# A change to a kernel

A Trainium2 kernel in raw Bass. Each change is traced through the code before it is run; then its result is given, and at the end why.

## The reference

~~~python
import numpy as np
import jax
import jax.numpy as jnp
def _softmax(x, axis=-1):
    return jax.nn.softmax(x, axis=axis)
def _gelu(x):
    return jax.nn.gelu(x, approximate=True)
def _silu(x):
    return jax.nn.silu(x)
def _sigmoid(x):
    return jax.nn.sigmoid(x)
def _layernorm(x, axis=-1, eps=1e-05):
    m = jnp.mean(x, axis=axis, keepdims=True)
    v = jnp.var(x, axis=axis, keepdims=True)
    return (x - m) / jnp.sqrt(v + eps)
def _scatter_add(tgt, idx, src, axis=0):
    return tgt.at[idx].add(src)
def _segment_sum(src, seg, n):
    return jax.ops.segment_sum(src, seg, n)
kernel_name = 'mk_adj_preln_d1_adj_r2_eeea70'
def setup_inputs(seed: int=0):
    np.random.seed(seed)
    _w = jnp.asarray
    def _rec_inputs():
        import jax
        import jax.numpy as jnp
        _gk = jax.random.key(seed)
        x = -0.0005207 + 1.001 * jax.random.normal(jax.random.fold_in(_gk, 1), (4096, 128), jnp.float32)
        _a = jax.random.bernoulli(jax.random.fold_in(_gk, 2), 0.00195312, (4096, 4096))
        adj = _a.astype(jnp.int32)
        return (x, adj)
    x, adj = _rec_inputs()
    def _L0_gnn_setup():
        import jax, jax.numpy as jnp
        import numpy as np
        ALPHA = 0.2
        MASK_VAL = -9000000000000000.0
        key = jax.random.key(seed)
        k1, k2, k3, k4 = jax.random.split(key, 4)
        N, Fin, Fout = (4096, 128, 128)
        h = jax.random.normal(k1, (N, Fin), dtype=jnp.float32)
        adj = jax.random.randint(k2, (N, N), 0, 2, dtype=jnp.int32)
        W = jax.random.normal(k3, (Fin, Fout), dtype=jnp.float32) * 0.06
        a = jax.random.normal(k4, (2 * Fout, 1), dtype=jnp.float32) * 0.06
        return {'h': h, 'adj': adj, 'W': W, 'a': a}
    _L0_gnn_all = _L0_gnn_setup()
    _L0_gnn_in = {k: v for k, v in _L0_gnn_all.items() if k in ('W', 'a')}
    del _L0_gnn_all
    return {'x': x, 'adj': adj, 'L0_gnn_W': _L0_gnn_in['W'], 'L0_gnn_a': _L0_gnn_in['a']}
def reference(x, adj, L0_gnn_W, L0_gnn_a):
    import jax
    import jax.numpy as jnp
    def _L0_gnn_ref(h, adj, W, a):
        import jax, jax.numpy as jnp
        import numpy as np
        ALPHA = 0.2
        MASK_VAL = -9000000000000000.0
        Fout = W.shape[1]
        Wh = h @ W
        a1, a2 = (a[:Fout, 0], a[Fout:, 0])
        e = (Wh @ a1)[:, None] + (Wh @ a2)[None, :]
        e = jnp.where(e > 0, e, ALPHA * e)
        e = jnp.where(adj > 0, e, MASK_VAL)
        attention = jax.nn.softmax(e, axis=1)
        h_prime = attention @ Wh
        return jax.nn.elu(h_prime)
    h = jnp.maximum(_layernorm(x, axis=-1), 0.0)
    x = x + _L0_gnn_ref(h, adj, L0_gnn_W, L0_gnn_a)
    return x
_drawn_inputs = setup_inputs
def setup_inputs(seed=0):
    import zlib
    import numpy as np
    out = dict(_drawn_inputs(seed))
    spreads = {}
    factors = {}
    for name, (base, spread) in spreads.items():
        noise = np.random.default_rng([zlib.crc32(name.encode()), seed]).standard_normal(out[name].shape)
        drawn = base * np.exp(spread * noise) if base else spread * noise
        out[name] = jnp.asarray(drawn.astype(out[name].dtype))
    for name, factor in factors.items():
        out[name] = (out[name] * factor).astype(out[name].dtype)
    return out
~~~

## The kernel

This version passes the check below. Parts that the changes do not touch are left out, as marked.

~~~python
from contextlib import ExitStack
import math
import concourse.bass as bass
from concourse import mybir
ALU = mybir.AluOpType
ACT = mybir.ActivationFunctionType
AX = mybir.AxisListType
F32 = mybir.dt.float32
F16 = mybir.dt.float16
BF16 = mybir.dt.bfloat16
I32 = mybir.dt.int32
U32 = mybir.dt.uint32
U8 = mybir.dt.uint8
P = 128
BT = 4
BLOCK = BT * P
CT = 2 * BT
CHUNK = CT * P
EPS = 1e-5
ALPHA = 0.2
B = 1.0 - ALPHA
LOG_WEIGHT = 7.5 * math.log(2.0)
LOG_VALUE = 10.0 * math.log(2.0)
SEED = 2.0 ** -50
WEIGHT_RANGE = (0.6, 60000.0)
VALUE_SQUARES = 60000.0 ** 2
VALUE_RMS = 4.0
MASKED = 9e15
RING = 4
WORDS = 4
PT = 3
def bass_graph_attention(nc: bass.Bass, x: bass.AP, adj: bass.AP, w: bass.AP, a: bass.AP, out: bass.AP):
    N, F = x.shape
    T = N // P
    NB = N // BLOCK
    G = NB // 2
    C = N // CHUNK
    U = NB
    V = F + 1
    W2 = F + 2
    VP = 160
    LO, HI = 0, 1
    BANKS = ((0, 3), (3, 6), (6, 8))
# ... lines 44 to 49 left out
    with ExitStack() as ctx:
        def sb(name, shape, dt):
            return ctx.enter_context(nc.sbuf_tensor(name, shape, dt))
        def ps(name, shape, dt):
            return ctx.enter_context(nc.psum_tensor(name, shape, dt))
        def sem(name):
            return ctx.enter_context(nc.semaphore(name))
        x_sb = sb("x_sb", [P, T, F], F32)
        raw = sb("raw", [P, RING, CT, BLOCK], I32)
        mask = sb("mask", [P, RING, CT, BLOCK], U8)
        words = sb("words", [P, WORDS, CHUNK], F32)
        g_row = sb("g_row", [P, N], F32)
        val = sb("val", [P, T, 2, VP], F16)
        wh_sb = sb("wh_sb", [P, T, W2], F32)
        h_t = sb("h_t", [P, 4, BLOCK], F32)
        hn = sb("hn", [P, 2, BT, F], F32)
        v32 = sb("v32", [P, 2, CT, F], F32)
# ... lines 67 to 89 left out
        dv = sb("dv", [P, T], F32)
        seed_row = sb("seed_row", [P, V], F32)
# ... lines 92 to 108 left out
        acc = ps("acc", [P, 4, 512], F32)
        mask_t = ps("mask_t", [P, 2, 2, 512], F32)
        aux = acc[:, 3, :]
# ... lines 112 to 116 left out
        def acc_tile(t):
            return acc[:, t // PT, (t % PT) * V:(t % PT + 1) * V]
        def acc_bank(k):
            t0, t1 = BANKS[k]
            return acc[:, k, 0:(t1 - t0) * V].rearrange("p (t v) -> p t v", v=V)
        def projected(bank, n):
            return bank[:, 0:n * W2].rearrange("p (t f) -> p t f", f=W2)
        def group(g):
            return slice(g * CT, (g + 1) * CT)
        def turned_bank(b):
            return mask_t[:, 1, b % 2, :]
        x_in = [sem(f"x_in{b}") for b in range(NB)]
        w_in = sem("w_in")
        raw_in = [[sem(f"raw_in{s}_{k}") for k in range(2)] for s in range(RING)]
        first_bytes = sem("first_bytes")
        act_bytes = sem("act_bytes")
# ... lines 133 to 138 left out
        consts = sem("consts")
# ... lines 140 to 145 left out
        hn_act = sem("hn_act")
# ... lines 147 to 152 left out
        ht_ready = sem("ht_ready")
        wh_ps = sem("wh_ps")
        wh_ready = sem("wh_ready")
        exps_ready = sem("exps_ready")
        word_ready = sem("word_ready")
        v32_first = sem("v32_first")
        v32_ready = sem("v32_ready")
        vh_ready = sem("vh_ready")
        vl_first = sem("vl_first")
        vl_ready = sem("vl_ready")
        z_ready = sem("z_ready")
        spread_ps = sem("spread_ps")
        grow_ready = sem("grow_ready")
        wh_sum = sem("wh_sum")
        mean_ps = sem("mean_ps")
        mean_ready = sem("mean_ready")
# ... lines 169 to 202 left out
        GEN_STEPS = 10
        OUT_DMAS = C - 1 + 4
        block = ctx.enter_context(nc.Block())
        def wait_bank(engine, c, k):
            if k < 2:
                engine.wait_ge(acc_done, 2 * c + k + 1)
            else:
                engine.wait_ge(words_free, U * BT * (c + 1))
        @block.sync
        def _(sp):
            def load_x(b):
                sp.dma_start(x_sb[:, b * BT:(b + 1) * BT, :], x_v[b]).then_inc(x_in[b], 16)
            def load_raw(n, k):
                sp.dma_start(raw[:, n % RING, k * BT:(k + 1) * BT], adj_v[n // U, k, n % U]).then_inc(raw_in[n % RING][k], 16)
            for b in range(4):
                load_x(b)
            load_raw(0, 0)
            for b in range(4, 6):
                load_x(b)
            load_raw(0, 1)
            for b in range(6, NB):
                load_x(b)
            for n in range(1, C * U):
                for k in range(2):
                    if n == RING and k == 0:
                        sp.wait_ge(first_bytes, 1)
                    elif n >= RING:
                        sp.wait_ge(act_bytes, 2 * (n - RING) + k)
                    load_raw(n, k)
            last = x_sb[:, (C - 1) * CT:C * CT]
            sp.wait_ge(last_res, 1)
            sp.dma_start(out_v[C - 1, :, 0, 0:3], last[:, 0:3]).then_inc(out_done, 16)
            sp.wait_ge(last_res, 2)
            sp.dma_start(out_v[C - 1, :, 0, 3:4], last[:, 3:4]).then_inc(out_done, 16)
            sp.dma_start(out_v[C - 1, :, 1, 0:2], last[:, 4:6]).then_inc(out_done, 16)
            sp.wait_ge(last_res, 3)
            sp.dma_start(out_v[C - 1, :, 1, 2:4], last[:, 6:8]).then_inc(out_done, 16)
            sp.wait_ge(general_ready, 1)
            with sp.If(sp.value_load(general[0:1, 0:1], min_val=0, max_val=1) > 0):
                sp.wait_ge(out_done, 16 * OUT_DMAS)
                with sp.Fori(0, NB) as b:
                    with sp.Fori(0, BT) as q:
                        sp.wait_ge(gen_res, b * BT + q + 1)
                        sp.nop(nofuse=True)
                        sp.dma_start(adj_rows, adj_rows_v[bass.ds(b, 1), :, bass.ds(q, 1)].rearrange("g p q j -> (g p q) j")
# ... lines 248 to 258 left out
        def _(pool):
            nc.gpsimd.memset(ident[:], 0.0).then_inc(ident_ready, 1)
            pool.wait_ge(ident_ready, 1)
            nc.gpsimd.affine_select(out=ident[:], in_=ident[:], compare_op=ALU.not_equal, fill=1.0, base=0,
                                    pattern=[[-1, P]], channel_multiplier=1).then_inc(ident_ready, 1)
            pool.wait_ge(ident_ready, 2)
            nc.gpsimd.tensor_copy(ident_b[:], ident[:]).then_inc(ident_ready, 1)
            nc.gpsimd.memset(ones[:], 1.0)
            nc.gpsimd.memset(seed_row[:], SEED).then_inc(consts, 1)
            pool.sem_inc(hp_ready, 1)
            def inverse_deviation(i, t0, t1):
                pool.wait_ge(var_ready, i + 1)
                nc.gpsimd.tensor_tensor(half_rstd[:, t0:t1], var4[:, t0:t1], minus_half[:, 0:t1 - t0], ALU.pow).then_inc(rstd_ready, 1)
            def centre(b):
                pool.wait_ge(mean_in, b // 2 + 2)
                pool.wait_ge(ht_ps, b - 1)
                for q in range(2, BT):
                    t = b * BT + q
                    last = nc.gpsimd.tensor_scalar(hn[:, b % 2, q], x_sb[:, t], -2.0, twice[:, t:t + 1], ALU.mult, ALU.add)
                last.then_inc(hn_pool, 1)
            def weigh(g):
                pool.wait_ge(z_ready, 2)
                if g == 2:
                    pool.wait_ge(vl_first, 2)
                if g == 3:
                    pool.wait_ge(vl_ready, 1)
                nc.gpsimd.tensor_tensor(v32[:, g % 2], wh_sb[:, group(g), 0:F],
                                        dv[:, group(g)].unsqueeze(2).broadcast_to([P, CT, F]), ALU.mult).then_inc(v32_ready, 1)
                pool.wait_ge(vh_ready, g + 2)
                nc.gpsimd.tensor_tensor(val[:, group(g), 1, 0:F], v32[:, g % 2], val[:, group(g), 0, 0:F], ALU.subtract
                                        ).then_inc(vl_ready, 1)
            inverse_deviation(0, 0, BT)
            inverse_deviation(1, BT, CT)
            for g in range(1, G):
                centre(2 * g)
                centre(2 * g + 1)
                inverse_deviation(g + 1, g * CT, (g + 1) * CT)
            for g in range(1, G):
                weigh(g)
            pool.wait_ge(vl_ready, G - 1)
            total = v32[:, 0]
            nc.gpsimd.tensor_tensor(total, wh_sb[:, group(0), 0:F], wh_sb[:, group(1), 0:F], ALU.add).then_inc(wh_sum, 1)
            for g in range(2, G):
                pool.wait_ge(wh_sum, g - 1)
                nc.gpsimd.tensor_tensor(total, total, wh_sb[:, group(g), 0:F], ALU.add).then_inc(wh_sum, 1)
            for i, n in enumerate((4, 2, 1)):
                pool.wait_ge(wh_sum, G - 1 + i)
                nc.gpsimd.tensor_tensor(total[:, 0:n], total[:, 0:n], total[:, n:2 * n], ALU.add).then_inc(wh_sum, 1)
            def tail(c):
                pool.wait_ge(rz_ready, c + 1)
                nc.gpsimd.tensor_tensor(hp[:], num[:, :, 0:F], rz[:].unsqueeze(2).broadcast_to([P, CT, F]), ALU.mult
                                        ).then_inc(hp_ready, 1)
                pool.wait_ge(hp_ready, c + 2)
                pool.nop(nofuse=True)
                nc.gpsimd.tensor_scalar(neg[:], hp[:], 0.0, None, ALU.min).then_inc(neg_ready, 1)
                pool.wait_ge(pos_ready, c + 1)
                nc.gpsimd.tensor_tensor(hp[:], hp[:], x_sb[:, group(c)], ALU.add).then_inc(sum_ready, 1)
                pool.wait_ge(res_ready, c + 1)
            pool.wait_ge(squares_ready, G)
# ... lines 318 to 333 left out
        def _(act):
# ... lines 335 to 338 left out
            def centre(b):
                act.wait_ge(mean_in, b + 1 if b < 2 else b // 2 + 2)
                if b >= 2:
                    act.wait_ge(ht_ps, b - 1)
                for q in range(2) if b >= 2 else range(2, BT):
                    t = b * BT + q
                    last = nc.scalar.activation(hn[:, b % 2, q], x_sb[:, t], ACT.Identity, scale=-2.0, bias=twice[:, t:t + 1])
                last.then_inc(hn_act, 1)
            def rectify(b):
                act.wait_ge(ht_ps, b + 1)
                if b >= 4:
                    act.wait_ge(wh_ps, 3 * (b // 2 - 2) + 3)
                nc.scalar.activation(h_t[:, b % 4], turned_bank(b), ACT.Relu, scale=-1.0).then_inc(ht_ready, 1)
            def exponentials(g0, g1):
                act.wait_ge(wh_ready, 3 * g1)
                tt = slice(g0 * CT, g1 * CT)
                f1, f2 = (wh_sb[:, tt, F + u] for u in range(2))
                for row, f, scale, bias in ((gq[:, 0, tt], f1, -B, log_weight), (gq[:, 1, tt], f2, B, log_weight),
                                            (dv[:, tt], f2, ALPHA, log_value)):
                    nc.scalar.activation(row, f, ACT.Exp, scale=scale, bias=bias[:, 0:1]).then_inc(exps_ready, 1)
            def high_values(g, t0, t1):
                if g == 0:
                    act.wait_ge(v32_first, t1 // BT)
                else:
                    act.wait_ge(v32_ready, g)
                nc.scalar.copy(val[:, g * CT + t0:g * CT + t1, 0, 0:F], v32[:, g % 2, t0:t1]).then_inc(vh_ready, 1)
            def to_bytes(c, u, k):
                n = c * U + u
                act.wait_ge(raw_in[u % RING][k], (2 * c + u // RING + 1) * 16)
                if n >= RING:
                    act.wait_ge(turned, n - RING + 1)
                nc.scalar.activation(mask[:, u % RING, k * BT:(k + 1) * BT], raw[:, u % RING, k * BT:(k + 1) * BT], ACT.Sigmoid,
                                     scale=64.0, bias=step_bias[:, 0:1]).then_inc(act_bytes, 1)
            def row_copy(g, k):
                act.wait_ge(spread_ps, 2 * g + k + 1)
                nc.scalar.copy(g_row[:, g * CHUNK + k * 512:g * CHUNK + (k + 1) * 512], mask_t[:, 0, k, :] if g == 0 else aux
                               ).then_inc(grow_ready, 1)
            def square(g):
                if g >= 1:
                    act.wait_ge(squares_ready, g)
                nc.scalar.activation(neg[:], val[:, group(g), 0, 0:F], ACT.Square, accum_out=squares[:, g:g + 1]
                                     ).then_inc(squares_ready, 1)
            centre(0)
            centre(1)
            act.wait_ge(wt_ps, 1)
            nc.scalar.copy(wa_t[:], aux[:, 0:W2]).then_inc(wt_ready, 1)
            rectify(0)
            act.wait_ge(wa_ps, 1)
            nc.scalar.copy(w_sb[:, F:W2], aux[:, F:W2]).then_inc(wa_ready, 1)
            rectify(1)
            centre(2)
# ... lines 390 to 392 left out
            rectify(3)
            row_copy(0, 0)
            row_copy(0, 1)
            high_values(0, 0, BT)
            to_bytes(0, 0, 1)
            centre(4)
            centre(5)
            rectify(4)
            rectify(5)
            high_values(0, BT, CT)
            centre(6)
            centre(7)
            to_bytes(0, 1, 0)
            rectify(6)
            rectify(7)
            to_bytes(0, 1, 1)
            exponentials(1, G)
            to_bytes(0, 2, 0)
            to_bytes(0, 2, 1)
            high_values(1, 0, CT)
            to_bytes(0, 3, 0)
            high_values(2, 0, CT)
            to_bytes(0, 3, 1)
            high_values(3, 0, CT)
            for i in range(2 * (G - 1)):
                row_copy(1 + i // 2, i % 2)
                to_bytes(0, 4 + i // 2, i % 2)
            to_bytes(0, 7, 0)
            to_bytes(0, 7, 1)
            act.wait_ge(vh_ready, 2 + G - 1)
            for g in range(G):
                square(g)
            def tail(c):
                act.wait_ge(neg_ready, c + 1)
                nc.scalar.activation(hp[:], hp[:], ACT.Relu).then_inc(pos_ready, 1)
                nc.scalar.activation(neg[:], neg[:], ACT.Exp).then_inc(ex_ready, 1)
            def store(c):
                act.wait_ge(res_ready, c + 1)
                act.dma_start(out_v[c].rearrange("p b q f -> p b (q f)"),
                              x_sb[:, group(c)].rearrange("p (b q) f -> p b (q f)", b=2)).then_inc(out_done, 16)
            for c in range(1, C):
                for u in range(6):
                    for k in range(2):
                        to_bytes(c, u, k)
                tail(c - 1)
# ... lines 438 to 465 left out
        def _(dve):
            links = [0]
            def link(ins):
                links[0] += 1
                ins.then_inc(dve_chain, 1)
                dve.wait_ge(dve_chain, links[0])
# ... lines 472 to 476 left out
            def row_halves(b):
                dve.wait_ge(x_in[b], 16)
                for t in range(b * BT, (b + 1) * BT):
                    last = nc.vector.bn_stats(stats[:, t, :], x_sb[:, t, :])
                return last
            def moments(i, t0, t1):
                tt = slice(t0, t1)
                nc.vector.tensor_tensor(twice[:, tt], stats[:, tt, 1], stats[:, tt, 4], ALU.add).then_inc(mean_in, 1)
                link(nc.vector.tensor_tensor(apart[:, tt], stats[:, tt, 1], stats[:, tt, 4], ALU.subtract))
                nc.vector.scalar_tensor_tensor(spread_sq[:, tt], stats[:, tt, 2], F * EPS, stats[:, tt, 5], ALU.add, ALU.add)
                link(nc.vector.tensor_tensor(apart[:, tt], apart[:, tt], apart[:, tt], ALU.mult))
                nc.vector.scalar_tensor_tensor(var4[:, tt], spread_sq[:, tt], 4.0 / F, apart[:, tt], ALU.mult, ALU.add
                                               ).then_inc(var_ready, 1)
            def centre(b):
                dve.wait_ge(mean_in, b + 1)
                for q in range(2):
                    t = b * BT + q
                    last = nc.vector.tensor_scalar(hn[:, b % 2, q], x_sb[:, t], -2.0, twice[:, t:t + 1], ALU.mult, ALU.add)
                last.then_inc(hn_dve, 1)
            def keep_projected(g, k):
                t0, t1 = BANKS[k]
                tt = slice(g * CT + t0, g * CT + t1)
                dve.wait_ge(wh_ps, 3 * g + k + 1)
                dve.wait_ge(rstd_ready, g + 2 if g else 1 + (t1 > BT))
                nc.vector.tensor_tensor(wh_sb[:, tt], projected(acc[:, k, :], t1 - t0),
                                        half_rstd[:, tt].unsqueeze(2).broadcast_to([P, t1 - t0, W2]), ALU.mult).then_inc(wh_ready, 1)
            def make_words(g0, g1, exps):
                tt = slice(g0 * CT, g1 * CT)
                dve.wait_ge(exps_ready, exps - 1)
                link(nc.vector.tensor_scalar(gq_hi[:, :, tt].bitcast(U32), gq[:, :, tt].bitcast(U32), 0xFFFFE000, None,
                                             ALU.bitwise_and))
                nc.vector.tensor_copy(gq_word_h[:, :, tt, HI], gq_hi[:, :, tt]).then_inc(word_ready, 1)
                nc.vector.tensor_tensor(gq_word_h[:, :, tt, LO], gq[:, :, tt], gq_hi[:, :, tt], ALU.subtract).then_inc(word_ready, 1)
            def split_weights_sums(g0, g1, exps):
                tt = slice(g0 * CT, g1 * CT)
                dve.wait_ge(exps_ready, exps)
                link(nc.vector.tensor_copy(val[:, tt, 0, F], dv[:, tt]))
                nc.vector.tensor_tensor(val[:, tt, 1, F], dv[:, tt], val[:, tt, 0, F], ALU.subtract).then_inc(z_ready, 1)
            def first_values(k):
                tt = slice(k * BT, (k + 1) * BT)
                dve.wait_ge(exps_ready, 3)
                nc.vector.tensor_tensor(v32[:, 0, tt], wh_sb[:, tt, 0:F], dv[:, tt].unsqueeze(2).broadcast_to([P, BT, F]), ALU.mult
                                        ).then_inc(v32_first, 1)
            def first_low_values(k):
                tt = slice(k * BT, (k + 1) * BT)
                dve.wait_ge(vh_ready, k + 1)
                nc.vector.tensor_tensor(val[:, tt, 1, 0:F], v32[:, 0, tt], val[:, tt, 0, 0:F], ALU.subtract).then_inc(vl_first, 1)
            def weights(c, u, q):
                n = c * U + u
                if q % 2 == 0:
                    if q == 0:
                        dve.wait_ge(turned, n + 1)
                if n >= 1:
                    dve.wait_ge(words_free, 4 * n + q - WORDS + 1)
                t = u * BT + q
                nc.vector.scalar_tensor_tensor(words[:, q], g_row[:, c * CHUNK:(c + 1) * CHUNK], gq_word[:, 1, t:t + 1],
                                               maskt_bytes[:, u % 2, q // 2, :, q % 2], ALU.max, ALU.mult).then_inc(words_ready, 1)
            def take_sums(c):
                dve.wait_ge(hp_ready, c + 1)
                for k, (t0, t1) in enumerate(BANKS):
                    wait_bank(dve, c, k)
                    nc.vector.tensor_tensor(num[:, t0:t1], acc_bank(k), seed_row[:].unsqueeze(1).broadcast_to([P, t1 - t0, V]), ALU.add
                                            ).then_inc(acc_free, 1)
                dve.wait_ge(acc_free, 3 * c + 3)
                nc.vector.reciprocal(rz[:], num[:, :, F]).then_inc(rz_ready, 1)
            def result(c):
                dve.wait_ge(ex_ready, c + 1)
                dve.wait_ge(sum_ready, c + 1)
                nc.vector.scalar_tensor_tensor(x_sb[:, group(c)], neg[:], -1.0, hp[:], ALU.add, ALU.add
                                               ).then_inc(res_ready, 1)
# ... lines 547 to 552 left out
            moments(2, CT, 2 * CT)
            for k in range(3):
                keep_projected(0, k)
            dve.wait_ge(raw_in[0][0], 16)
            nc.vector.tensor_scalar(mask[:, 0, 0:BT], raw[:, 0, 0:BT], 0, None, ALU.is_gt).then_inc(first_bytes, 1)
            make_words(0, 1, 3)
            first_values(0)
            split_weights_sums(0, 1, 3)
            row_halves(4)
            link(row_halves(5))
            moments(3, 2 * CT, 3 * CT)
            first_low_values(0)
            first_values(1)
            for k in range(3):
                keep_projected(1, k)
            row_halves(6)
            link(row_halves(7))
            moments(4, 3 * CT, 4 * CT)
            first_low_values(1)
            for k in range(3):
                keep_projected(2, k)
            dve.wait_ge(grow_ready, 2)
            weights(0, 0, 0)
            weights(0, 0, 1)
            for k in range(3):
                keep_projected(3, k)
            weights(0, 0, 2)
            weights(0, 0, 3)
            for u in range(1, U):
                for q in range(BT):
                    if (u, q) == (1, 2):
                        make_words(1, G, 6)
                        split_weights_sums(1, G, 6)
                        dve.wait_ge(word_ready, 4)
                    if (u, q) == (7, 2):
                        dve.wait_ge(mean_ps, 1)
                        dve.wait_ge(consts, 6)
                        nc.vector.tensor_scalar(seed_row[:, 0:F], aux[:, 0:F], SEED / N, None, ALU.mult).then_inc(mean_ready, 1)
                    weights(0, u, q)
            dve.wait_ge(mean_ready, 1)
            for c in range(1, C):
                dve.wait_ge(grow_ready, 2 * c + 2)
                for u in range(U):
                    for q in range(BT):
# ... lines 597 to 602 left out
            W = 2 * T
# ... lines 604 to 610 left out
            def last_result(k):
                t0, t1 = BANKS[k]
                dve.wait_ge(last_ex, k + 1)
                nc.vector.scalar_tensor_tensor(x_sb[:, last + t0:last + t1], neg[:, t0:t1], 1.0, hp[:, t0:t1], ALU.min, ALU.add
                                               ).then_inc(last_res, 1)
# ... lines 616 to 636 left out
            with dve.If(dve.value_load(general[0:1, 0:1], min_val=0, max_val=1) > 0):
# ... lines 638 to 640 left out
                with dve.Fori(0, T) as t:
                    step = [0]
                    def then(ins):
                        step[0] += 1
                        ins.then_inc(gen_step, 1)
                        dve.wait_ge(gen_step, t * GEN_STEPS + step[0])
# ... lines 647 to 657 left out
                    for half in range(2):
                        dve.wait_ge(gen_turned, 2 * t + half + 1)
                        nc.vector.tensor_copy(keep[:, half * N // 2:(half + 1) * N // 2].rearrange("p (b j) -> p b j", j=512),
                                              acc[:]).then_inc(gen_copied, 1)
                    dve.wait_ge(gen_exp, t + 1)
                    then(nc.vector.reciprocal(row_sum[:, 1:2], row_sum[:, 0:1]))
                    dve.wait_ge(gen_prod, t + 1)
                    then(nc.vector.tensor_scalar(hp_tile, mask_t[:, 1, 1, 0:F], row_sum[:, 1:2], None, ALU.mult))
                    nc.vector.tensor_scalar(neg_tile, hp_tile, 0.0, None, ALU.min).then_inc(gen_neg, 1)
                    then(nc.vector.tensor_scalar(pos_tile, hp_tile, 0.0, None, ALU.max))
                    then(nc.vector.tensor_tensor(pos_tile, pos_tile, x_tile, ALU.add))
# ... lines 669 to 672 left out
        def _(pe):
            pe.wait_ge(ident_ready, 3)
            pe.wait_ge(consts, 6)
            def turn_x(b):
                pe.wait_ge(hn_act, b + 1)
                if b < 2:
                    pe.wait_ge(hn_dve, b + 1)
                else:
                    pe.wait_ge(hn_pool, b - 1)
                    pe.wait_ge(ht_ready, b - 1)
                for q in range(BT):
                    last = nc.tensor.transpose(turned_bank(b)[:, q * P:(q + 1) * P], hn[:, b % 2, q], ident[:])
                last.then_inc(ht_ps, 1)
            def project(g, k):
                t0, t1 = BANKS[k]
                pe.wait_ge(ht_ready, 2 * g + 1 + (t1 > BT))
                if g >= 1:
                    pe.wait_ge(wh_ready, 3 * (g - 1) + k + 1)
                bank = projected(acc[:, k, :], PT)
                for t in range(t0, t1):
                    last = nc.tensor.matmul(bank[:, t - t0], h_t[:, (2 * g + t // BT) % 4, (t % BT) * P:(t % BT + 1) * P], w_sb[:],
                                            start=True, stop=True)
                last.then_inc(wh_ps, 1)
            def spread_words(g, k):
                pe.wait_ge(word_ready, 4 if g else 2)
                bank = mask_t[:, 0, k, :] if g == 0 else aux
                for q in range(BT):
                    t = g * CT + k * BT + q
                    last = nc.tensor.transpose(bank[:, q * P:(q + 1) * P], gq_word[:, 0, t:t + 1].broadcast_to([P, P]), ident[:])
                last.then_inc(spread_ps, 1)
            def turn(c, u):
                n = c * U + u
                pe.wait_ge(act_bytes, 2 * n + 1)
                if n >= 2:
                    pe.wait_ge(words_ready, 4 * (n - 1))
                for h in range(2):
                    for t in range(CT):
                        last = nc.tensor.transpose(maskt_pairs[:, u % 2, h, t * P:(t + 1) * P], mask_pairs[:, u % RING, t, :, h], ident_b[:])
                last.then_inc(turned, 1)
            def product(c, u, q):
                n = c * U + u
                first = (u, q) == (0, 0)
                pe.wait_ge(words_ready, 4 * n + q + 1)
                tile = u * BT + q
                for t in range(CT):
                    if first and t % PT == 0:
                        if c == 0:
                            pe.wait_ge(wh_ready, 3 * (G - 1) + t // PT + 1)
                        else:
                            pe.wait_ge(acc_free, 3 * (c - 1) + t // PT + 1)
                    high = words_h[:, q, t * P:(t + 1) * P, HI]
                    low = words_h[:, q, t * P:(t + 1) * P, LO]
                    nc.tensor.matmul(acc_tile(t), high, val[:, tile, 0, 0:V], start=first and t % PT == 0, stop=False, skip_group_check=True)
                    nc.tensor.matmul(acc_tile(t), high, val[:, tile, 1, 0:V], start=False, stop=False, skip_group_check=True)
                    last = nc.tensor.matmul(acc_tile(t), low, val[:, tile, 0, 0:V], start=False, stop=False, skip_group_check=True)
                    if (u, q) == (U - 1, BT - 1) and t in (2, 5):
                        last.then_inc(acc_done, 1)
                last.then_inc(words_free, 1)
# ... lines 731 to 744 left out
            def keep_awake(n):
                for _ in range(n):
                    nc.tensor.matmul(mask_t[:, 0, 0, :], ident_b[:], ident_b[:].unsqueeze(1).broadcast_to([P, BT, P]), start=True, stop=True)
# ... lines 748 to 750 left out
            nc.tensor.transpose(aux[:, 0:F], w_sb[:, 0:F], ident[:])
            nc.tensor.transpose(aux[:, F:W2], a_sb[:], ident[0:2, 0:2]).then_inc(wt_ps, 1)
            keep_awake(2)
            pe.wait_ge(wt_ready, 1)
            nc.tensor.matmul(aux[:, F:W2], wa_t[:, 0:F], wa_t[:, F:W2], start=True, stop=True).then_inc(wa_ps, 1)
            turn_x(1)
            pe.wait_ge(wa_ready, 1)
# ... lines 758 to 764 left out
            spread_words(0, 1)
            for k in range(3):
                project(1, k)
            turn_x(4)
            turn_x(5)
            pe.wait_ge(grow_ready, 2)
            pe.wait_ge(first_bytes, 1)
            turn(0, 0)
            for k in range(3):
                project(2, k)
            turn_x(6)
            turn_x(7)
            for k in range(3):
                project(3, k)
            for u in range(U):
                if u == 0:
                    pe.wait_ge(z_ready, 1)
                if u == 2:
                    pe.wait_ge(z_ready, 2)
                if u < 2:
                    pe.wait_ge(vl_first, u + 1)
                elif u % 2 == 0:
                    pe.wait_ge(vl_ready, u // 2)
                if u >= U // 2:
                    turn(0, u + 1)
                for q in range(BT):
                    product(0, u, q)
                    if q == 1 and u < U // 2:
                        if u == 0:
                            pe.wait_ge(ht_ready, NB)
                        turn(0, u + 1)
                    if u in (2, 3, 4) and q % 2 == 0:
                        i = 2 * (u - 2) + q // 2
                        if i >= 1:
                            pe.wait_ge(grow_ready, 2 + i)
                        spread_words(1 + i // 2, i % 2)
                    if (u, q) == (6, 3):
                        pe.wait_ge(grow_ready, 2 * G)
                        pe.wait_ge(wh_sum, G + 2)
                        nc.tensor.matmul(aux[:, 0:F], ones[:].broadcast_to([P, P]), v32[:, 0, 0], start=True, stop=True
                                         ).then_inc(mean_ps, 1)
            for c in range(1, C):
                for u in range(U):
# ... lines 808 to 813 left out
            pe.wait_ge(check_ready, 1)
            pe.wait_ge(mean_ready, 1)
            nc.tensor.matmul(aux[0:1, 0:2], ones[:], check[:], start=True, stop=True).then_inc(check_ps, 1)
            pe.wait_ge(general_ready, 1)
            with pe.If(pe.value_load(general[0:1, 0:1], min_val=0, max_val=1) > 0):
# ... lines 819 to 835 left out
_INS = ['x', 'adj', 'L0_gnn_W', 'L0_gnn_a']
_OUTS = [((4096, 128), 'float32')]
def kernel(**inputs):
# ... lines 839 to 844 left out
    for name in _INS:
        a = _np.ascontiguousarray(inputs[name])
        arrays[f"in_{name}_dram"] = a
        args.append(nc.dram_tensor(f"in_{name}_dram", a.shape, _mybir.dt.from_np(a.dtype), kind="ExternalInput").ap())
    for i, (shape, dtype) in enumerate(_OUTS):
        dt = _mybir.dt.from_np(_np.dtype(dtype))
        args.append(nc.dram_tensor(f"out_{i}_dram", shape, dt, kind="ExternalOutput").ap())
# ... lines 852 to 856 left out
~~~

## The check

Each version is built for the chip and then run in the instruction-level simulator with its race detector on. The run must end, and the outputs must be finite and agree with the reference within bounds. A version can fail by a data race, a semaphore race, a deadlock, NaN or inf, wrong values, a read of memory that it has not written, or a refusal by the build. The simulator fills memory that was never written with NaN and refuses most reads of bytes that still belong to an earlier tile.

## Change 1, to the kernel above

~~~diff
--- before.py
+++ after.py
@@ -124,7 +124,9 @@
         def group(g):
             return slice(g * CT, (g + 1) * CT)
         def turned_bank(b):
-            return mask_t[:, 1, b % 2, :]
+            return mask_t[:, 1, b % 2, :] if b < 6 else aux
+        def projected_bank(g, k):
+            return acc[:, k, :] if g < 3 else aux
         x_in = [sem(f"x_in{b}") for b in range(NB)]
         w_in = sem("w_in")
         raw_in = [[sem(f"raw_in{s}_{k}") for k in range(2)] for s in range(RING)]
@@ -158,6 +160,7 @@
         v32_first = sem("v32_first")
         v32_ready = sem("v32_ready")
         vh_ready = sem("vh_ready")
+        vh_first = sem("vh_first")
         vl_first = sem("vl_first")
         vl_ready = sem("vl_ready")
         z_ready = sem("z_ready")
@@ -216,18 +219,19 @@
                 sp.dma_start(raw[:, n % RING, k * BT:(k + 1) * BT], adj_v[n // U, k, n % U]).then_inc(raw_in[n % RING][k], 16)
             for b in range(4):
                 load_x(b)
-            load_raw(0, 0)
+            for k in range(2):
+                load_raw(0, k)
             for b in range(4, 6):
                 load_x(b)
-            load_raw(0, 1)
-            for b in range(6, NB):
-                load_x(b)
             for n in range(1, C * U):
+                if n == 2:
+                    for b in range(6, NB):
+                        load_x(b)
                 for k in range(2):
-                    if n == RING and k == 0:
-                        sp.wait_ge(first_bytes, 1)
-                    elif n >= RING:
-                        sp.wait_ge(act_bytes, 2 * (n - RING) + k)
+                    if n == RING:
+                        sp.wait_ge(first_bytes, k + 1)
+                    elif n > RING:
+                        sp.wait_ge(act_bytes, 2 * (n - RING) + k - 1)
                     load_raw(n, k)
             last = x_sb[:, (C - 1) * CT:C * CT]
             sp.wait_ge(last_res, 1)
@@ -272,30 +276,40 @@
             def centre(b):
                 pool.wait_ge(mean_in, b // 2 + 2)
                 pool.wait_ge(ht_ps, b - 1)
-                for q in range(2, BT):
+                for q in range(2 if b < 6 else 0, BT):
                     t = b * BT + q
                     last = nc.gpsimd.tensor_scalar(hn[:, b % 2, q], x_sb[:, t], -2.0, twice[:, t:t + 1], ALU.mult, ALU.add)
                 last.then_inc(hn_pool, 1)
-            def weigh(g):
-                pool.wait_ge(z_ready, 2)
-                if g == 2:
-                    pool.wait_ge(vl_first, 2)
-                if g == 3:
-                    pool.wait_ge(vl_ready, 1)
-                nc.gpsimd.tensor_tensor(v32[:, g % 2], wh_sb[:, group(g), 0:F],
-                                        dv[:, group(g)].unsqueeze(2).broadcast_to([P, CT, F]), ALU.mult).then_inc(v32_ready, 1)
-                pool.wait_ge(vh_ready, g + 2)
-                nc.gpsimd.tensor_tensor(val[:, group(g), 1, 0:F], v32[:, g % 2], val[:, group(g), 0, 0:F], ALU.subtract
-                                        ).then_inc(vl_ready, 1)
+            def values(b):
+                tt = slice(b * BT, (b + 1) * BT)
+                nc.gpsimd.tensor_tensor(v32[:, b % 2, 0:BT], wh_sb[:, tt, 0:F], dv[:, tt].unsqueeze(2).broadcast_to([P, BT, F]), ALU.mult
+                                        ).then_inc(v32_ready, 1)
+                pool.wait_ge(v32_ready, b)
+                nc.gpsimd.tensor_copy(val[:, tt, 0, 0:F], v32[:, b % 2, 0:BT]).then_inc(vh_ready, 1)
+                pool.wait_ge(vh_ready, b)
+                nc.gpsimd.tensor_tensor(val[:, tt, 1, 0:F], v32[:, b % 2, 0:BT], val[:, tt, 0, 0:F], ALU.subtract).then_inc(vl_ready, 1)
             inverse_deviation(0, 0, BT)
             inverse_deviation(1, BT, CT)
-            for g in range(1, G):
+            for g in (1, 2):
                 centre(2 * g)
                 centre(2 * g + 1)
                 inverse_deviation(g + 1, g * CT, (g + 1) * CT)
-            for g in range(1, G):
-                weigh(g)
-            pool.wait_ge(vl_ready, G - 1)
+                if g == 1:
+                    pool.wait_ge(z_ready, 1)
+                    pool.wait_ge(first_bytes, 2)
+                    values(1)
+            pool.wait_ge(z_ready, 2)
+            values(2)
+            values(3)
+            centre(6)
+            centre(7)
+            inverse_deviation(4, 3 * CT, 4 * CT)
+            values(4)
+            values(5)
+            pool.wait_ge(z_ready, 3)
+            values(6)
+            values(7)
+            pool.wait_ge(vl_ready, NB - 1)
             total = v32[:, 0]
             nc.gpsimd.tensor_tensor(total, wh_sb[:, group(0), 0:F], wh_sb[:, group(1), 0:F], ALU.add).then_inc(wh_sum, 1)
             for g in range(2, G):
@@ -356,12 +370,9 @@
                 for row, f, scale, bias in ((gq[:, 0, tt], f1, -B, log_weight), (gq[:, 1, tt], f2, B, log_weight),
                                             (dv[:, tt], f2, ALPHA, log_value)):
                     nc.scalar.activation(row, f, ACT.Exp, scale=scale, bias=bias[:, 0:1]).then_inc(exps_ready, 1)
-            def high_values(g, t0, t1):
-                if g == 0:
-                    act.wait_ge(v32_first, t1 // BT)
-                else:
-                    act.wait_ge(v32_ready, g)
-                nc.scalar.copy(val[:, g * CT + t0:g * CT + t1, 0, 0:F], v32[:, g % 2, t0:t1]).then_inc(vh_ready, 1)
+            def first_high_values():
+                act.wait_ge(v32_first, 1)
+                nc.scalar.copy(val[:, 0:BT, 0, 0:F], v32[:, 0, 0:BT]).then_inc(vh_first, 1)
             def to_bytes(c, u, k):
                 n = c * U + u
                 act.wait_ge(raw_in[u % RING][k], (2 * c + u // RING + 1) * 16)
@@ -393,33 +404,35 @@
             rectify(3)
             row_copy(0, 0)
             row_copy(0, 1)
-            high_values(0, 0, BT)
-            to_bytes(0, 0, 1)
+            first_high_values()
+            to_bytes(0, 1, 0)
             centre(4)
             centre(5)
             rectify(4)
             rectify(5)
-            high_values(0, BT, CT)
-            centre(6)
-            centre(7)
-            to_bytes(0, 1, 0)
+            to_bytes(0, 1, 1)
+            exponentials(1, G - 1)
+            for u in (2, 3):
+                for k in range(2):
+                    to_bytes(0, u, k)
+            to_bytes(0, 4, 0)
             rectify(6)
+            to_bytes(0, 4, 1)
             rectify(7)
-            to_bytes(0, 1, 1)
-            exponentials(1, G)
-            to_bytes(0, 2, 0)
-            to_bytes(0, 2, 1)
-            high_values(1, 0, CT)
-            to_bytes(0, 3, 0)
-            high_values(2, 0, CT)
-            to_bytes(0, 3, 1)
-            high_values(3, 0, CT)
-            for i in range(2 * (G - 1)):
-                row_copy(1 + i // 2, i % 2)
-                to_bytes(0, 4 + i // 2, i % 2)
-            to_bytes(0, 7, 0)
-            to_bytes(0, 7, 1)
-            act.wait_ge(vh_ready, 2 + G - 1)
+            for u in (5, 6):
+                for k in range(2):
+                    to_bytes(0, u, k)
+            exponentials(G - 1, G)
+            for k in range(2):
+                to_bytes(0, 7, k)
+            for g in (1, 2):
+                for k in range(2):
+                    row_copy(g, k)
+            for k in range(2):
+                to_bytes(1, 0, k)
+            for k in range(2):
+                row_copy(3, k)
+            act.wait_ge(vh_ready, NB - 1)
             for g in range(G):
                 square(g)
             def tail(c):
@@ -431,7 +444,7 @@
                 act.dma_start(out_v[c].rearrange("p b q f -> p b (q f)"),
                               x_sb[:, group(c)].rearrange("p (b q) f -> p b (q f)", b=2)).then_inc(out_done, 16)
             for c in range(1, C):
-                for u in range(6):
+                for u in range(1 if c == 1 else 0, 6):
                     for k in range(2):
                         to_bytes(c, u, k)
                 tail(c - 1)
@@ -498,7 +511,7 @@
                 tt = slice(g * CT + t0, g * CT + t1)
                 dve.wait_ge(wh_ps, 3 * g + k + 1)
                 dve.wait_ge(rstd_ready, g + 2 if g else 1 + (t1 > BT))
-                nc.vector.tensor_tensor(wh_sb[:, tt], projected(acc[:, k, :], t1 - t0),
+                nc.vector.tensor_tensor(wh_sb[:, tt], projected(projected_bank(g, k), t1 - t0),
                                         half_rstd[:, tt].unsqueeze(2).broadcast_to([P, t1 - t0, W2]), ALU.mult).then_inc(wh_ready, 1)
             def make_words(g0, g1, exps):
                 tt = slice(g0 * CT, g1 * CT)
@@ -512,15 +525,13 @@
                 dve.wait_ge(exps_ready, exps)
                 link(nc.vector.tensor_copy(val[:, tt, 0, F], dv[:, tt]))
                 nc.vector.tensor_tensor(val[:, tt, 1, F], dv[:, tt], val[:, tt, 0, F], ALU.subtract).then_inc(z_ready, 1)
-            def first_values(k):
-                tt = slice(k * BT, (k + 1) * BT)
+            def first_values():
                 dve.wait_ge(exps_ready, 3)
-                nc.vector.tensor_tensor(v32[:, 0, tt], wh_sb[:, tt, 0:F], dv[:, tt].unsqueeze(2).broadcast_to([P, BT, F]), ALU.mult
+                nc.vector.tensor_tensor(v32[:, 0, 0:BT], wh_sb[:, 0:BT, 0:F], dv[:, 0:BT].unsqueeze(2).broadcast_to([P, BT, F]), ALU.mult
                                         ).then_inc(v32_first, 1)
-            def first_low_values(k):
-                tt = slice(k * BT, (k + 1) * BT)
-                dve.wait_ge(vh_ready, k + 1)
-                nc.vector.tensor_tensor(val[:, tt, 1, 0:F], v32[:, 0, tt], val[:, tt, 0, 0:F], ALU.subtract).then_inc(vl_first, 1)
+            def first_low_values():
+                dve.wait_ge(vh_first, 1)
+                nc.vector.tensor_tensor(val[:, 0:BT, 1, 0:F], v32[:, 0, 0:BT], val[:, 0:BT, 0, 0:F], ALU.subtract).then_inc(vl_first, 1)
             def weights(c, u, q):
                 n = c * U + u
                 if q % 2 == 0:
@@ -553,42 +564,45 @@
             moments(2, CT, 2 * CT)
             for k in range(3):
                 keep_projected(0, k)
-            dve.wait_ge(raw_in[0][0], 16)
-            nc.vector.tensor_scalar(mask[:, 0, 0:BT], raw[:, 0, 0:BT], 0, None, ALU.is_gt).then_inc(first_bytes, 1)
-            make_words(0, 1, 3)
-            first_values(0)
+            for k in range(2):
+                dve.wait_ge(raw_in[0][k], 16)
+                nc.vector.tensor_scalar(mask[:, 0, k * BT:(k + 1) * BT], raw[:, 0, k * BT:(k + 1) * BT], 0, None, ALU.is_gt
+                                        ).then_inc(first_bytes, 1)
+                if k == 0:
+                    make_words(0, 1, 3)
+            first_values()
             split_weights_sums(0, 1, 3)
             row_halves(4)
             link(row_halves(5))
             moments(3, 2 * CT, 3 * CT)
-            first_low_values(0)
-            first_values(1)
+            first_low_values()
             for k in range(3):
                 keep_projected(1, k)
-            row_halves(6)
-            link(row_halves(7))
-            moments(4, 3 * CT, 4 * CT)
-            first_low_values(1)
+            dve.wait_ge(grow_ready, 2)
+            weights(0, 0, 0)
             for k in range(3):
                 keep_projected(2, k)
-            dve.wait_ge(grow_ready, 2)
-            weights(0, 0, 0)
-            weights(0, 0, 1)
-            for k in range(3):
-                keep_projected(3, k)
-            weights(0, 0, 2)
-            weights(0, 0, 3)
-            for u in range(1, U):
-                for q in range(BT):
-                    if (u, q) == (1, 2):
-                        make_words(1, G, 6)
-                        split_weights_sums(1, G, 6)
-                        dve.wait_ge(word_ready, 4)
-                    if (u, q) == (7, 2):
-                        dve.wait_ge(mean_ps, 1)
-                        dve.wait_ge(consts, 6)
-                        nc.vector.tensor_scalar(seed_row[:, 0:F], aux[:, 0:F], SEED / N, None, ALU.mult).then_inc(mean_ready, 1)
-                    weights(0, u, q)
+            for w in range(1, U * BT):
+                u, q = w // BT, w % BT
+                weights(0, u, q)
+                if w == 4:
+                    make_words(1, G - 1, 6)
+                    split_weights_sums(1, G - 1, 6)
+                    dve.wait_ge(word_ready, 4)
+                if w in (5, 7):
+                    last = row_halves(6 + (w - 5) // 2)
+                if w == 7:
+                    link(last)
+                    moments(4, 3 * CT, 4 * CT)
+                if w in (16, 18, 20):
+                    keep_projected(3, (w - 16) // 2)
+                if w == 23:
+                    make_words(G - 1, G, 9)
+                    split_weights_sums(G - 1, G, 9)
+                    dve.wait_ge(word_ready, 6)
+            dve.wait_ge(mean_ps, 1)
+            dve.wait_ge(consts, 6)
+            nc.vector.tensor_scalar(seed_row[:, 0:F], aux[:, 0:F], SEED / N, None, ALU.mult).then_inc(mean_ready, 1)
             dve.wait_ge(mean_ready, 1)
             for c in range(1, C):
                 dve.wait_ge(grow_ready, 2 * c + 2)
@@ -674,27 +688,31 @@
             pe.wait_ge(ident_ready, 3)
             pe.wait_ge(consts, 6)
             def turn_x(b):
-                pe.wait_ge(hn_act, b + 1)
                 if b < 2:
                     pe.wait_ge(hn_dve, b + 1)
                 else:
                     pe.wait_ge(hn_pool, b - 1)
-                    pe.wait_ge(ht_ready, b - 1)
+                if b < 6:
+                    pe.wait_ge(hn_act, b + 1)
+                if b >= 2:
+                    pe.wait_ge(ht_ready, b - 1 if b < 6 else b)
                 for q in range(BT):
                     last = nc.tensor.transpose(turned_bank(b)[:, q * P:(q + 1) * P], hn[:, b % 2, q], ident[:])
                 last.then_inc(ht_ps, 1)
             def project(g, k):
                 t0, t1 = BANKS[k]
                 pe.wait_ge(ht_ready, 2 * g + 1 + (t1 > BT))
-                if g >= 1:
+                if g in (1, 2):
                     pe.wait_ge(wh_ready, 3 * (g - 1) + k + 1)
-                bank = projected(acc[:, k, :], PT)
+                if g == 3 and k >= 1:
+                    pe.wait_ge(wh_ready, 3 * g + k)
+                bank = projected(projected_bank(g, k), PT)
                 for t in range(t0, t1):
                     last = nc.tensor.matmul(bank[:, t - t0], h_t[:, (2 * g + t // BT) % 4, (t % BT) * P:(t % BT + 1) * P], w_sb[:],
                                             start=True, stop=True)
                 last.then_inc(wh_ps, 1)
             def spread_words(g, k):
-                pe.wait_ge(word_ready, 4 if g else 2)
+                pe.wait_ge(word_ready, (2, 4, 4, 6)[g])
                 bank = mask_t[:, 0, k, :] if g == 0 else aux
                 for q in range(BT):
                     t = g * CT + k * BT + q
@@ -702,7 +720,10 @@
                 last.then_inc(spread_ps, 1)
             def turn(c, u):
                 n = c * U + u
-                pe.wait_ge(act_bytes, 2 * n + 1)
+                if n:
+                    pe.wait_ge(act_bytes, 2 * n)
+                else:
+                    pe.wait_ge(first_bytes, 2)
                 if n >= 2:
                     pe.wait_ge(words_ready, 4 * (n - 1))
                 for h in range(2):
@@ -717,7 +738,7 @@
                 for t in range(CT):
                     if first and t % PT == 0:
                         if c == 0:
-                            pe.wait_ge(wh_ready, 3 * (G - 1) + t // PT + 1)
+                            pe.wait_ge(wh_ready, 3 * (G - 2) + t // PT + 1)
                         else:
                             pe.wait_ge(acc_free, 3 * (c - 1) + t // PT + 1)
                     high = words_h[:, q, t * P:(t + 1) * P, HI]
@@ -765,40 +786,42 @@
             spread_words(0, 1)
             for k in range(3):
                 project(1, k)
+            pe.wait_ge(grow_ready, 2)
+            turn(0, 0)
             turn_x(4)
             turn_x(5)
-            pe.wait_ge(grow_ready, 2)
-            pe.wait_ge(first_bytes, 1)
-            turn(0, 0)
             for k in range(3):
                 project(2, k)
-            turn_x(6)
-            turn_x(7)
-            for k in range(3):
-                project(3, k)
             for u in range(U):
+                if u % 2 == 0:
+                    pe.wait_ge(z_ready, (0, 2, 2, 3)[u // 2] or 1)
                 if u == 0:
-                    pe.wait_ge(z_ready, 1)
-                if u == 2:
-                    pe.wait_ge(z_ready, 2)
-                if u < 2:
-                    pe.wait_ge(vl_first, u + 1)
-                elif u % 2 == 0:
-                    pe.wait_ge(vl_ready, u // 2)
+                    pe.wait_ge(vl_first, 1)
+                else:
+                    pe.wait_ge(vl_ready, u)
                 if u >= U // 2:
                     turn(0, u + 1)
                 for q in range(BT):
                     product(0, u, q)
+                    w = u * BT + q
                     if q == 1 and u < U // 2:
                         if u == 0:
-                            pe.wait_ge(ht_ready, NB)
+                            pe.wait_ge(ht_ready, 6)
                         turn(0, u + 1)
-                    if u in (2, 3, 4) and q % 2 == 0:
-                        i = 2 * (u - 2) + q // 2
-                        if i >= 1:
+                    if w == 9:
+                        turn_x(6)
+                    if w == 11:
+                        turn_x(7)
+                    if w in (13, 15, 17):
+                        project(3, (w - 13) // 2)
+                    if w in (19, 20, 21, 22, 25, 27):
+                        i = (19, 20, 21, 22, 25, 27).index(w)
+                        if i == 0:
+                            pe.wait_ge(wh_ready, 3 * G)
+                        else:
                             pe.wait_ge(grow_ready, 2 + i)
                         spread_words(1 + i // 2, i % 2)
-                    if (u, q) == (6, 3):
+                    if w == 29:
                         pe.wait_ge(grow_ready, 2 * G)
                         pe.wait_ge(wh_sum, G + 2)
                         nc.tensor.matmul(aux[:, 0:F], ones[:].broadcast_to([P, P]), v32[:, 0, 0], start=True, stop=True
~~~

### Trace

1. Hunks in order.
- `turned_bank(b)`: b = 6, 7 move from `mask_t[:, 1, ...]` to `aux` (acc bank 3). New `projected_bank(g, k)`: g = 3 uses `aux`.
- New semaphore `vh_first`.
- SP: x loads 6, 7 come after raw loads 0 and 1; the `first_bytes` and `act_bytes` counts change.
- Pool: `centre(6)` and `centre(7)` take all four tiles; `values(1..7)` replaces `weigh`, on `v32[:, b % 2, 0:BT]`.
- ACT: the high-value copies shrink to `first_high_values`; `to_bytes`, `rectify`, `exponentials` and `row_copy` are reordered.
- DVE: both halves of byte block 0; the group 3 work moves inside the `w` loop; the seed update goes last.
- PE: new waits in `turn_x`, `project`, `spread_words` and `turn`; `turn_x(6)`, `turn_x(7)` and `project(3, k)` move inside the product loop.

2. Raw ring and byte counts. ACT no longer converts block 0, so `act_bytes` reaches 1 at (0,1,0) and 2n when block n is complete. SP at n = 5 waits for 1 + k, which is block 1 half k; n = 8 waits for 7 + k, block 4. At n = 4 it waits `first_bytes` k+1, after the DVE read of that half. `turn` waits `2 * n`, and for n = 0 `first_bytes` 2. For n = 8 the 16th increment is to_bytes(1,0,1), and the c = 1 loop then starts at u = 1. The counts agree.

3. Does `values` overwrite `v32` too early? `values(2)` reuses slot 0 after `first_low_values`. That instruction raises `vl_first`, PE waits for it before product 0, `words_free` 1 admits DVE weights 4, and `z_ready` 2 follows. Pool waits `z_ready` 2, so the chain closes. `values(3)` reuses slot 1 after `values(1)`: the wait `vh_ready` 2 in `values(2)` is on a later Pool instruction, and each core works on its own partitions in order, so this closes too. Each `values(b)` waits for counts b, and only Pool raises `v32_ready` and `vh_ready` now. The copy of tiles 0..3 uses `vh_first`.

4. Words and exponentials. `make_words(1, G-1, 6)` after w = 4 covers tiles 8..23 and `make_words(G-1, G, 9)` after w = 23 covers 24..31, each before first use. `exponentials(1, 3)` waits `wh_ready` 9 and `exponentials(3, 4)` waits 12. These match three increments per group.

5. Is there a cycle? At w = 9, `turn_x(6)` needs `hn_pool` 5. Pool `centre(6)` needs `mean_in` 5, raised by DVE after weights 7, which needs `words_free` 4. PE has issued products 0..9 by then. At w = 15, `project(3, 1)` needs `wh_ready` 10, from DVE after weights 16, which needs `turned` 5 (turn(0,4) at w = 13) and `words_free` 13. At w = 19, `wh_ready` 12 needs weights 20: `turned` 6, `words_free` 17. At u = 7, turn(0,8) needs `act_bytes` 16; ACT reaches it after row copies of groups 1 and 2, whose spreads ran at w = 19..22. `row_copy(3, k)` comes later and is fed at w = 25 and 27. No cycle appears.

6. `mask_t` banks. turn(0,0) writes the half that `spread_words(0, k)` used, after `grow_ready` 2. turn(0,1) comes after `ht_ready` 6, and x blocks 0..5 are the only ones left in `mask_t[:, 1]`. That closes.

7. Now `aux`, which holds several things in turn. `turn_x(6)` at w = 9 writes it; `rectify(6)` reads it. `turn_x(7)` at w = 11 waits `ht_ready` 7 (`b - 1 if b < 6 else b`), so `rectify(6)` is over. `rectify(7)` must then read `aux` and raise `ht_ready` to 8.

8. What holds `project(3, 0)` until that read is done? Its wait is `pe.wait_ge(ht_ready, 2 * g + 1 + (t1 > BT))`. With BANKS[0] = (0, 3), t1 = 3 is not above 4, so the value is 7, already met at `turn_x(7)`. The line `if g == 3 and k >= 1` gives k = 0 no further wait, and `if g in (1, 2)` skips g = 3. It then writes columns 0..389 of `aux` by matmul. Its operand is h_t slot (6 + 0) % 4 = 2, which `rectify(6)` wrote, so the operand demands nothing of `rectify(7)`.

9. Could a wait between w = 11 and w = 13 cover it indirectly? At u = 3, `vl_ready` 3 comes from `values(3)`, ahead of `centre(6)` on Pool. Products 12 and 13 wait `words_ready` 13 and 14; those weights need `turned` 4 and earlier `words_free`. turn(0,4) at w = 13 waits `act_bytes` 8 and `words_ready` 12. The ACT order is to_bytes(0,4,0), rectify(6), to_bytes(0,4,1), rectify(7); the eighth increment is to_bytes(0,4,1), just ahead of `rectify(7)`. Nothing PE has waited for comes from ACT after `rectify(7)`.

10. Thus PE may write acc bank 3 while ACT is reading it, or before. The 16 transposes of turn(0,4) take time, yet they order nothing across engines. The Trainium skill's PSUM page says any TensorE write and ScalarE read in one bank and quadrant at once is a collision, with no stall by the hardware. The first ordering wait is `project(3, 1)`, with `ht_ready` 8, two products later.

11. The remaining uses of `aux` in the c = 0 loop: `project(3, 1)` and `project(3, 2)` wait `wh_ready` 10 and 11; spreads from w = 19 wait `wh_ready` 12, then successive `grow_ready`; the mean matmul waits `grow_ready` 8 and `wh_sum` 6. The DVE seed update waits `mean_ps`. All are ordered. Left-out lines (ACT 438-465, PE 808-813) lie after this point.

12. Forecast: the counts and the interleaving hold, and no deadlock is found. The one fault is `project(3, 0)` overwriting `aux` with `ht_ready` only at 7 while `rectify(7)` still reads it. It is unordered on every schedule, so the race detector should report a PE write against an ACT read before values are compared.

Verdict before the run: it fails with a data race (chance of passing: 7 in 100).

### Result

The version failed with a data race.

~~~text
PsumBankConflict: PSUM bank conflict (core 0): PE WRITE(acc) and the earlier Activation READ(acc) both use PSUM bank 3, partitions 0-31, and nothing orders them: the earlier instruction is Activation instruction #42 and engine PE is only synchronized with Activation instructions through #41.
Prior Instruction I-472 : ACT Activation wait:S[wh_ps]>=6 out=[dt.float32@h_t_set+1536:[[2048, 128], [1, 512]]] in=[dt.float32@acc_set+1536:[[2048, 128], [1, 512]], 0, -1, 0] func=ActivationFunctionType.Relu  update:S[ht_ready]++1
Current Instruction I-1943 :  PE Matmult wait:S[ht_ready]>=7 out=[dt.float32@acc_set+1536:[[2048, 128], [1, 130]]] in=[dt.float32@w_sb_set:[[130, 128], [1, 130]], dt.float32@h_t_set+1024:[[2048, 128], [1, 128]]] start_tensor_calc=True stop_tensor_calc=True tile_size=(128, 128) tile_position=(0, 0) 
~~~

## Trying a fix

Step 8 already found this fault. I-1943 is `project(3, 0)` writing acc bank 3 after `ht_ready` >= 7; I-472, Activation instruction #42, is `rectify(7)`, which still reads that bank and raises `ht_ready` to 8. The repair must make the first group 3 projection wait for 8.

~~~diff
--- before.py
+++ after.py
@@ -702,5 +702,5 @@
             def project(g, k):
                 t0, t1 = BANKS[k]
-                pe.wait_ge(ht_ready, 2 * g + 1 + (t1 > BT))
+                pe.wait_ge(ht_ready, 2 * g + 1 + (t1 > BT or g == 3))
                 if g in (1, 2):
                     pe.wait_ge(wh_ready, 3 * (g - 1) + k + 1)
~~~

For group 3 every bank now waits for `ht_ready` 8, so `rectify(7)` has read `aux` before `project(3, 0)` writes it. `rectify(7)` needs `ht_ps` 8, issued at w = 11, `wh_ps` 6, and the byte conversions of block 4, which need `turned` 1; none depends on the blocked projection, so no cycle arises. Groups 0 to 2 keep their counts. The main risk is a second fault that the first one hid, perhaps in left-out lines. Chance of passing: 86 in 100.

The patched version passed the check.

The run confirms that the new count orders the pair and that no fault hidden behind it fails the check; the patched version was not run on a chip. The patch cures the fault and adds order only at `project(3, 0)`, since banks 1 and 2 of group 3 already waited for 8. It gives up the overlap of that projection with `rectify(7)`; PE's later instructions queue behind the wait. Nothing of the change is undone.

## Why change 1 failed

The deciding rule is on the PSUM page of the Trainium skill: a TensorE write and a ScalarE read of one bank and quadrant together raise an error and spoil the read. The chip is exposed whenever the two overlap, and an earlier write would replace the transposed data. How often: not run.

Before the change the count 7 was enough: `project(3, 0)` wrote bank 0 of `acc` while `rectify(7)` read `mask_t`.

The trace in hindsight. The forecast was right, by the cause reported. Steps 8 and 9 decided it, and both hold: `ht_ready` 7 for `project(3, 0)`, and `act_bytes` 8 ending just ahead of `rectify(7)`. Recounted: columns 0..389 from 3 × 130, h_t slot 2, `wh_ready` 10 to 12, 16 transposes in turn(0,4), `ht_ready` 8 at `project(3, 1)`.

Step 6 rests partly on the left-out definition of `maskt_pairs`. The patched version passes with only this wait changed, which supports the closures in steps 2 to 6 and 11 for the simulator; on a chip they are not run.

To carry over. When a PSUM buffer is moved into a bank that another stage also uses, recompute each wait's number at every index and check that it, or an earlier wait, covers the other engines' last accesses to the new bank in the same quadrants, since a count that sufficed for the data operand may not cover the bank's reuse.
